# Two graph attention layers, the second eight-headed, over 32 graphs

A Trainium2 kernel in raw Bass, and a series of changes to it. Each change is traced through the code, then its result is given.

Five engine programs run the same software pipeline over 32 graphs. In step `2 * i + k` they start graph k + 2, project graph k + 1, attend over graph k and finish graph k − 1, with k counted from the pair that `i` selects. The first and last five steps are unrolled, and `Fori` covers the steps between, two per trip. Buffers made by `pair` alternate between two halves, `logits` and `e` are rings of four, and eight PSUM banks are shared by the stages. Only semaphores order the engines: compute counts grow by one per operation through `count`, and each DMA in a step adds 16 to the semaphore of its half, awaited through `dma_count`.

## The inputs

The reference program's inputs, by name, type and shape:

~~~text
x: float32 [32, 256, 256]
adj: float32 [32, 256, 256]
L0_gnn_W_fc: float32 [256, 256]
L0_gnn_b_fc: float32 [256]
L0_gnn_w_q: float32 [256, 1]
L0_gnn_b_q: float32 [1]
L0_gnn_w_k: float32 [256, 1]
L0_gnn_b_k: float32 [1]
L1_gnn_W_q: float32 [256, 256]
L1_gnn_b_q: float32 [256]
L1_gnn_W_k: float32 [256, 256]
L1_gnn_b_k: float32 [256]
L1_gnn_W_v: float32 [256, 256]
L1_gnn_b_v: float32 [256]
L1_gnn_w_g: float32 [512]
L1_gnn_b_g: float32 []
~~~

## The kernel

This version passes the check below.

~~~python
from contextlib import ExitStack
import concourse.bass as bass
from concourse import mybir
F32 = mybir.dt.float32
F32R = mybir.dt.float32r
ALU = mybir.AluOpType
ACT = mybir.ActivationFunctionType
P = 128
BATCH, NODES, FEAT = 32, 256, 256
HEADS = 8
HD = FEAT // HEADS
NT = NODES // P
FT = FEAT // P
GROUPS = HEADS // 4
STACK = 3 * HD
RING = 4
LAG = 2
NEG_BIG = -1e9
SLOPE = 0.01
EPS = 1e-9
SCALE = float(HD) ** -0.5
STACK_COPIES = 12
Q_HI, Q_LO, K_HI, K_LO = range(4)
STACK_PARTS = ((Q_HI, K_HI), (Q_LO, K_HI), (Q_HI, K_LO))
def build(nc, x, adj, W_fc, b_fc, w_q, b_q, w_k, b_k, W_q, b_q1, W_k, b_k1, W_v, b_v, w_g, b_g, out):
    ctx = ExitStack()
    with ctx:
        def sb(name, shape, dt=F32):
            return ctx.enter_context(nc.sbuf_tensor(name, shape, dt))
        def sem(name):
            return ctx.enter_context(nc.semaphore(name))
        def pair(name, shape, dt=F32):
            return [sb(f"{name}{i}", shape, dt) for i in range(2)]
        ident = sb("ident", [P, P])
        W0 = sb("W0", [P, FT, FEAT + 2])
        row_wq = sb("row_wq", [P, FEAT])
        row_wk = sb("row_wk", [P, FEAT])
        row_bfc = sb("row_bfc", [P, FEAT])
        row_bv = sb("row_bv", [P, FEAT])
        junk = sb("junk", [P, FEAT])
        dots = sb("dots", [P, 2])
        bqk = sb("bqk", [P, 2])
        qk_bias = sb("qk_bias", [P, NT, 2])
        bfc_col = sb("bfc_col", [P, FT])
        bq_raw = sb("bq_raw", [P, FT])
        bq_col = sb("bq_col", [P, FT])
        bk_col = sb("bk_col", [P, FT])
        wq_raw = sb("wq_raw", [P, FT, FEAT])
        wk_raw = sb("wk_raw", [P, FT, FEAT])
        wv_raw = sb("wv_raw", [P, FT, FEAT])
        wg_raw = sb("wg_raw", [P, 2, FT])
        bg_raw = sb("bg_raw", [P, 1])
        wq_s = sb("wq_s", [P, FT, FEAT])
        wv_s = sb("wv_s", [P, FT, FEAT + 2])
        wq_hi, wq_lo = sb("wq_hi", [P, FT, FEAT], F32R), sb("wq_lo", [P, FT, FEAT], F32R)
        wk_hi, wk_lo = sb("wk_hi", [P, FT, FEAT], F32R), sb("wk_lo", [P, FT, FEAT], F32R)
        wv_hi, wv_lo = sb("wv_hi", [P, FT, FEAT + 2], F32R), sb("wv_lo", [P, FT, FEAT + 2], F32R)
        ac_bias = sb("ac_bias", [P, NT, 2])
        eps_col = sb("eps_col", [P, 1])
        x_nat = pair("x_nat", [P, NT, FEAT])
        adj_nat = pair("adj_nat", [P, NT, NODES])
        xT = sb("xT", [P, FT, NODES])
        feat = sb("feat", [P, NT, FEAT])
        qk = sb("qk", [P, NT, 2])
        penalty = sb("penalty", [P, NT, NODES])
        masked = sb("masked", [P, NT, NODES])
        top0 = sb("top0", [P, NT])
        top0q = sb("top0q", [P, NT])
        top0s = sb("top0s", [P, NT])
        shift0 = sb("shift0", [P, NT])
        sloped = sb("sloped", [P, NT, NODES])
        leaky = sb("leaky", [P, NT, NODES])
        p0 = sb("p0", [P, NT, NODES])
        sum0 = sb("sum0", [P, NT])
        rec0 = sb("rec0", [P, NT])
        p0n = sb("p0n", [P, NT, NODES])
        p0T = sb("p0T", [P, NT, NODES])
        x1T = sb("x1T", [P, FT, NODES])
        x1_hi = sb("x1_hi", [P, FT, NODES], F32R)
        x1_lo = sb("x1_lo", [P, FT, NODES], F32R)
        logw = pair("logw", [P, NT, NODES])
        x1n = pair("x1n", [P, NT, FEAT])
        parts = sb("parts", [P, 4, GROUPS, NODES], F32R)
        q_hi, q_lo, k_hi, k_lo = (parts[:, n, :, :] for n in (Q_HI, Q_LO, K_HI, K_LO))
        stacks = pair("stacks", [P, 4, 2, GROUPS, NODES], F32R)
        V = pair("V", [P, NT, FEAT])
        ac = sb("ac", [P, NT, 2])
        bias = pair("bias", [P, NT, NODES])
        logits = sb("logits", [P, RING, NT, NODES])
        least = sb("least", [P, HEADS, NT])
        e = sb("e", [P, RING, NT, NODES])
        sums = pair("sums", [P, NT, HEADS])
        rec = sb("rec", [P, NT, HEADS])
        eT = sb("eT", [P, HEADS, NT, NODES])
        oT = sb("oT", [P, GROUPS, NODES])
        y = sb("y", [P, NT, FEAT])
        y_out = pair("y_out", [P, NT, FEAT])
        bank = [ctx.enter_context(nc.psum_tensor(f"bank{i}", [P, 512], F32)) for i in range(8)]
        A, B, S0, S1, T0, T1, O, ON = bank
        S, T = (S0, S1), (T0, T1)
        def halves(b):
            return b[:, :].rearrange("p (t n) -> p t n", t=2)
        s_w = sem("weights_loaded")
        s_ident0, s_ident = sem("ident_zeroed"), sem("ident_ready")
        s_w0, s_wsc, s_whi, s_wready = sem("w0_ready"), sem("weights_scaled"), sem("weights_hi"), sem("weights_ready")
        s_dots, s_cols, s_eps = sem("dots_ready"), sem("bias_columns_ready"), sem("eps_ready")
        x_in = [sem(f"x_loaded{i}") for i in range(2)]
        adj_in = [sem(f"adj_loaded{i}") for i in range(2)]
        xT_ps, xT_sb = sem("xT_made"), sem("xT_copied")
        feat_ps, feat_sb, qk_sb = sem("feat_made"), sem("feat_copied"), sem("qk_copied")
        krow_ps, penalty_sb, masked_sb = sem("krow_made"), sem("penalty_ready"), sem("masked_ready")
        shift_a, shift_b, shift_sb = sem("top0q_ready"), sem("top0s_ready"), sem("shift0_ready")
        sloped_sb = sem("sloped_ready")
        leaky_sb, p0_sb, rec0_sb, p0n_sb = sem("leaky_ready"), sem("p0_ready"), sem("rec0_ready"), sem("p0n_ready")
        p0T_ps, p0T_sb, av0_ps = sem("p0T_made"), sem("p0T_copied"), sem("x1_products_made")
        x1T_sb, x1hi_sb, x1lo_sb = sem("x1T_ready"), sem("x1_hi_ready"), sem("x1_lo_ready")
        x1n_ps, x1n_sb = sem("x1n_made"), sem("x1n_ready")
        q_ps, qhi_sb, qlo_sb = sem("q_made"), sem("q_hi_ready"), sem("q_lo_ready")
        k_ps, khi_sb, klo_sb = sem("k_made"), sem("k_hi_ready"), sem("k_lo_ready")
        stacked = [sem(f"parts_stacked{i}") for i in range(2)]
        v_ps, v_sb, ac_sb, crow_ps = sem("v_made"), sem("v_copied"), sem("ac_ready"), sem("crow_made")
        logw_sb, bias_sb = sem("logw_ready"), sem("bias_ready")
        scores_ps = sem("scores_made")
        logits_sb = sem("logits_ready")
        e_sb = sem("e_ready")
        eT_ps = sem("eT_made")
        eT_act = sem("eT_copied_by_scalar")
        eT_dve = sem("eT_copied_by_vector")
        av_ps, oT_sb = sem("values_made"), sem("oT_copied")
        on_ps, rec_sb, y_sb, yout_sb = sem("out_transposed"), sem("rec_ready"), sem("y_ready"), sem("y_out_ready")
        stored = [sem(f"out_stored{i}") for i in range(2)]
        dve_beat, pool_beat = sem("vector_has_waited"), sem("gpsimd_has_waited")
        def count(i, k, per=1, more=0):
            return i * (2 * per) + (k * per + more)
        def dma_count(i, k, dmas=1):
            return i * (16 * dmas) + 16 * dmas * (k // 2 + 1)
        def take_waits(engine, i, beat):
            if not isinstance(i, int):
                engine.sem_inc(beat, 1)
        def past(i, k, n):
            return not isinstance(i, int) or k >= n
        def over_graphs(engine, step):
            for k in (-3, -2, -1, 0, 1):
                step(0, k)
            pairs = (BATCH - 4) // 2
            with engine.Fori(1, pairs) as i:
                for k in (0, 1):
                    step(i, k)
            for k in range(2 * pairs, BATCH + 1):
                step(0, k)
        def stage(i, k):
            if not isinstance(i, int):
                return True, True, True, True
            return (k >= -2 and k + 2 < BATCH, k >= -1 and k + 1 < BATCH, 0 <= k < BATCH, k >= 1)
        block = ctx.enter_context(nc.Block())
        @block.sync
        def _(sp):
            def feat_rows(w):
                return w.rearrange("(t p) n -> p t n", p=P)
            def col(w):
                return w.rearrange("(t p) -> p t", p=P)
            def row(w):
                return w.partition_broadcast(P)
            loads = [
                (W0[:, :, 0:FEAT], feat_rows(W_fc)),
                (row_wq[:, :], row(w_q.rearrange("d o -> (d o)"))), (row_wk[:, :], row(w_k.rearrange("d o -> (d o)"))),
                (row_bfc[:, :], row(b_fc)), (row_bv[:, :], row(b_v)),
                (bqk[:, 0:1], row(b_q)), (bqk[:, 1:2], row(b_k)),
                (bfc_col[:, :], col(b_fc)), (bq_raw[:, :], col(b_q1)), (bk_col[:, :], col(b_k1)),
                (wq_raw[:, :, :], feat_rows(W_q)), (wk_raw[:, :, :], feat_rows(W_k)), (wv_raw[:, :, :], feat_rows(W_v)),
                (wg_raw[:, :, :], w_g.rearrange("(a t p) -> p a t", a=2, p=P)),
                (bg_raw[:, :], row(b_g)),
            ]
            assert len(loads) == LOADS
            with nc.allow_non_contiguous_dma(reason="bias columns"):
                for dst, src in loads:
                    sp.dma_start(dst, src).then_inc(s_w, 16)
            def stack(dst, done):
                for n, (a, b) in enumerate(STACK_PARTS):
                    for r in range(4):
                        d = dst[HD * n:HD * n + HD, r, :, :, :]
                        src = parts[HD * r:HD * r + HD, a:b + 1:b - a, :, :]
                        sp.dma_start(d.bitcast(F32), src.bitcast(F32)).then_inc(done, 16)
            def step(i, k):
                front, proj, heads, rest = stage(i, k)
                if not isinstance(i, int) or 0 <= k + 3 < BATCH:
                    b = i * 2 + (k + 3)
                    if past(i, k + 3, 2):
                        sp.wait_ge(xT_ps, count(i, k + 2))
                    sp.dma_start(x_nat[(k + 3) % 2][:, :, :],
                                 x[bass.ds(b, 1), :, :].rearrange("b (t p) n -> p (b t) n", p=P)).then_inc(x_in[(k + 3) % 2], 16)
                    if past(i, k + 3, 2):
                        sp.wait_ge(penalty_sb, count(i, k + 2))
                        sp.wait_ge(logw_sb, count(i, k + 2))
                    sp.dma_start(adj_nat[(k + 3) % 2][:, :, :],
                                 adj[bass.ds(b, 1), :, :].rearrange("b (t p) n -> p (b t) n", p=P)).then_inc(adj_in[(k + 3) % 2], 16)
                if proj:
                    sp.wait_ge(qlo_sb, count(i, k + 2))
                    sp.wait_ge(qhi_sb, count(i, k + 2))
                    sp.wait_ge(klo_sb, count(i, k + 2))
                    sp.wait_ge(khi_sb, count(i, k + 2))
                    stack(stacks[(k + 1) % 2], stacked[(k + 1) % 2])
                if rest:
                    sp.wait_ge(yout_sb, count(i, k))
                    sp.dma_start(out[bass.ds(i * 2 + (k - 1), 1), :, :].rearrange("b (t p) n -> p (b t) n", p=P),
                                 y_out[(k - 1) % 2][:, :, :]).then_inc(stored[(k - 1) % 2], 16)
            over_graphs(sp, step)
            for half in stored:
                sp.wait_ge(half, 16 * BATCH // 2)
        @block.gpsimd
        def _(pool):
            nc.gpsimd.memset(ident[:, :], 0.0).then_inc(s_ident0, 1)
            nc.gpsimd.memset(eps_col[:, :], EPS).then_inc(s_eps, 1)
            nc.gpsimd.memset(ac_bias[:, :, :], 0.0).then_inc(s_eps, 1)
            pool.wait_ge(s_ident0, 1)
            nc.gpsimd.affine_select(out=ident[:, :], in_=ident[:, :], compare_op=ALU.not_equal, fill=1.0,
                                    base=0, pattern=[[-1, P]], channel_multiplier=1).then_inc(s_ident, 1)
            def step(i, k):
                front, proj, heads, rest = stage(i, k)
                if front:
                    if past(i, k + 2, 1):
                        pool.wait_ge(masked_sb, count(i, k + 2))
                    pool.wait_ge(adj_in[k % 2], dma_count(i, k + 2))
                    take_waits(pool, i, pool_beat)
                    nc.gpsimd.tensor_scalar(penalty[:, :, :], adj_nat[k % 2][:, :, :], -1.0, -NEG_BIG,
                                            ALU.add, ALU.mult).then_inc(penalty_sb, 1)
                if rest:
                    pool.wait_ge(y_sb, count(i, k))
                    pool.wait_ge(x1n_sb, count(i, k))
                    if past(i, k - 1, 2):
                        pool.wait_ge(stored[k % 2], dma_count(i, k - 2))
                    nc.gpsimd.tensor_tensor(y_out[(k - 1) % 2][:, :, :], y[:, :, :], x1n[(k - 1) % 2][:, :, :],
                                            ALU.add).then_inc(yout_sb, 1)
                if front:
                    pool.wait_ge(masked_sb, count(i, k + 3))
                    pool.wait_ge(qk_sb, count(i, k + 3))
                    take_waits(pool, i, pool_beat)
                    for t in range(NT):
                        op = nc.gpsimd.tensor_scalar(sloped[:, t, :], masked[:, t, :], qk[:, t, 0:1], SLOPE, ALU.add, ALU.mult)
                    op.then_inc(sloped_sb, 1)
                    if past(i, k + 2, 1):
                        pool.wait_ge(p0T_ps, count(i, k + 2))
                    pool.wait_ge(rec0_sb, count(i, k + 3))
                    pool.wait_ge(p0_sb, count(i, k + 3))
                    take_waits(pool, i, pool_beat)
                    for t in range(NT):
                        op = nc.gpsimd.tensor_scalar(p0n[:, t, :], p0[:, t, :], rec0[:, t:t + 1], None, ALU.mult)
                    op.then_inc(p0n_sb, 1)
                    pool.wait_ge(x1T_sb, count(i, k + 3))
                    take_waits(pool, i, pool_beat)
                    nc.gpsimd.tensor_copy(x1_hi[:, :, :], x1T[:, :, :]).then_inc(x1hi_sb, 1)
                    pool.wait_ge(x1hi_sb, count(i, k + 3))
                    nc.gpsimd.tensor_tensor(x1_lo[:, :, :], x1T[:, :, :], x1_hi[:, :, :].bitcast(F32),
                                            ALU.subtract).then_inc(x1lo_sb, 1)
            over_graphs(pool, step)
        @block.scalar
        def _(act):
            nc.scalar.preload_act_table_set("natural_log_exp_and_others")
            act.wait_ge(s_w, 16 * LOADS)
            nc.scalar.mul(wq_s[:, :, :], wq_raw[:, :, :], -SCALE).then_inc(s_wsc, 1)
            nc.scalar.mul(bq_col[:, :], bq_raw[:, :], -SCALE).then_inc(s_cols, 1)
            nc.scalar.copy(wv_s[:, :, 0:FEAT], wv_raw[:, :, :]).then_inc(s_wsc, 1)
            nc.scalar.mul(wv_s[:, :, FEAT:FEAT + 2], wg_raw[:, :, :].rearrange("p a t -> p t a"), -1.0).then_inc(s_wsc, 1)
            act.wait_ge(s_eps, 2)
            for t in range(NT):
                op = nc.scalar.mul(ac_bias[:, t, 0:1], bg_raw[:, :], -1.0)
            op.then_inc(s_cols, 1)
            act.wait_ge(s_wsc, 3)
            nc.scalar.copy(wq_hi[:, :, :], wq_s[:, :, :]).then_inc(s_whi, 1)
            nc.scalar.copy(wk_hi[:, :, :], wk_raw[:, :, :]).then_inc(s_whi, 1)
            nc.scalar.copy(wv_hi[:, :, :], wv_s[:, :, :]).then_inc(s_whi, 1)
            act.wait_ge(s_cols, 3)
            def exps(i, k, h):
                act.wait_ge(logits_sb, count(i, k, HEADS, h + 1))
                if past(i, k, 1) or h >= RING:
                    act.wait_ge(eT_ps, count(i, k, HEADS, h + 1 - RING))
                for t in range(NT):
                    op = nc.scalar.activation(e[:, h % RING, t, :], logits[:, h % RING, t, :], ACT.Exp,
                                              bias=least[:, h, t:t + 1], scale=-1.0, accum_out=sums[k % 2][:, t, h:h + 1])
                op.then_inc(e_sb, 1)
            def copy_eT(i, k, h):
                act.wait_ge(eT_ps, count(i, k, HEADS, h + 1))
                nc.scalar.copy(eT[:, h, :, :], halves(T[h % 2])).then_inc(eT_act, 1)
            def copy_oT(i, k, g):
                act.wait_ge(av_ps, count(i, k, GROUPS, g + 1))
                if g == 0 and past(i, k, 1):
                    act.wait_ge(on_ps, count(i, k))
                nc.scalar.copy(oT[:, g, :], halves(O)[:, g, :]).then_inc(oT_sb, 1)
            def step(i, k):
                front, proj, heads, rest = stage(i, k)
                if rest:
                    copy_oT(i, k - 1, 1)
                if front:
                    act.wait_ge(xT_ps, count(i, k + 3))
                    nc.scalar.copy(xT[:, :, :], halves(A)).then_inc(xT_sb, 1)
                if heads:
                    exps(i, k, 0)
                if proj:
                    act.wait_ge(q_ps, count(i, k + 2))
                    for g in range(GROUPS):
                        op = nc.scalar.activation(q_hi[:, g, :], halves(B)[:, g, :], ACT.Identity, bias=bq_col[:, g:g + 1])
                    op.then_inc(qhi_sb, 1)
                if heads:
                    exps(i, k, 1)
                if front:
                    act.wait_ge(feat_ps, count(i, k + 3))
                    for t, half in enumerate((A, B)):
                        op = nc.scalar.copy(feat[:, t, :], half[:, 0:FEAT])
                    op.then_inc(feat_sb, 1)
                if heads:
                    copy_eT(i, k, 0)
                    exps(i, k, 2)
                if proj:
                    act.wait_ge(k_ps, count(i, k + 2))
                    for g in range(GROUPS):
                        op = nc.scalar.activation(k_hi[:, g, :], halves(B)[:, g, :], ACT.Identity, bias=bk_col[:, g:g + 1])
                    op.then_inc(khi_sb, 1)
                if heads:
                    exps(i, k, 3)
                if heads:
                    copy_eT(i, k, 2)
                    exps(i, k, 4)
                if front:
                    act.wait_ge(shift_sb, count(i, k + 3))
                    act.wait_ge(leaky_sb, count(i, k + 3))
                    for t in range(NT):
                        op = nc.scalar.activation(p0[:, t, :], leaky[:, t, :], ACT.Exp, bias=shift0[:, t:t + 1],
                                                  accum_out=sum0[:, t:t + 1])
                    op.then_inc(p0_sb, 1)
                if heads:
                    exps(i, k, 5)
                if proj:
                    act.wait_ge(v_ps, count(i, k + 2))
                    for t, half in enumerate((A, B)):
                        op = nc.scalar.copy(V[(k + 1) % 2][:, t, :], half[:, 0:FEAT])
                    op.then_inc(v_sb, 1)
                if heads:
                    copy_eT(i, k, 4)
                    exps(i, k, 6)
                    copy_oT(i, k, 0)
                    exps(i, k, 7)
                if front:
                    act.wait_ge(adj_in[k % 2], dma_count(i, k + 2))
                    if past(i, k + 2, 2):
                        act.wait_ge(bias_sb, count(i, k + 1))
                    nc.scalar.activation(logw[k % 2][:, :, :], adj_nat[k % 2][:, :, :], ACT.Ln,
                                         bias=eps_col[:, 0:1]).then_inc(logw_sb, 1)
                if heads:
                    copy_eT(i, k, 6)
            over_graphs(act, step)
        @block.vector
        def _(dve):
            dve.wait_ge(s_w, 16 * LOADS)
            for n, row_w in enumerate((row_wq, row_wk)):
                for t in range(FT):
                    nc.vector.tensor_tensor_reduce(junk[:, :], W0[:, t, 0:FEAT], row_w[:, :], 1.0, 0.0, ALU.mult,
                                                   ALU.add, W0[:, t, FEAT + n:FEAT + n + 1]).then_inc(s_w0, 1)
                    dve.wait_ge(s_w0, 3 * n + t + 1)
                nc.vector.tensor_tensor_reduce(junk[:, :], row_bfc[:, :], row_w[:, :], 1.0, 0.0, ALU.mult, ALU.add,
                                               dots[:, n:n + 1]).then_inc(s_w0, 1)
                dve.wait_ge(s_w0, 3 * n + 3)
            for t in range(NT):
                op = nc.vector.tensor_tensor(qk_bias[:, t, :], dots[:, :], bqk[:, :], ALU.add)
            op.then_inc(s_cols, 1)
            dve.wait_ge(s_whi, 3)
            nc.vector.tensor_tensor(wq_lo[:, :, :], wq_s[:, :, :], wq_hi[:, :, :].bitcast(F32), ALU.subtract).then_inc(s_wready, 1)
            nc.vector.tensor_tensor(wk_lo[:, :, :], wk_raw[:, :, :], wk_hi[:, :, :].bitcast(F32), ALU.subtract).then_inc(s_wready, 1)
            nc.vector.tensor_tensor(wv_lo[:, :, :], wv_s[:, :, :], wv_hi[:, :, :].bitcast(F32), ALU.subtract).then_inc(s_wready, 1)
            dve.wait_ge(s_cols, 3)
            def add_bias(i, k, h):
                if h == 0:
                    dve.wait_ge(bias_sb, count(i, k + 1))
                if past(i, k, 1) or h >= RING:
                    dve.wait_ge(e_sb, count(i, k, HEADS, h + 1 - RING))
                dve.wait_ge(scores_ps, count(i, k, HEADS, h + 1))
                take_waits(dve, i, dve_beat)
                for t in range(NT):
                    op = nc.vector.tensor_tensor_reduce(logits[:, h % RING, t, :], halves(S[h % 2])[:, t, :], bias[k % 2][:, t, :],
                                                        1.0, 3.0e38, ALU.add, ALU.min, least[:, h, t:t + 1])
                op.then_inc(logits_sb, 1)
            def copy_eT(i, k, h):
                dve.wait_ge(eT_ps, count(i, k, HEADS, h + 1))
                nc.vector.tensor_copy(eT[:, h, :, :], halves(T[h % 2])).then_inc(eT_dve, 1)
            def step(i, k):
                front, proj, heads, rest = stage(i, k)
                if rest:
                    dve.wait_ge(e_sb, count(i, k, HEADS))
                    nc.vector.reciprocal(rec[:, :, :], sums[(k - 1) % 2][:, :, :]).then_inc(rec_sb, 1)
                if heads:
                    add_bias(i, k, 0)
                    add_bias(i, k, 1)
                if proj:
                    dve.wait_ge(qhi_sb, count(i, k + 2))
                    for g in range(GROUPS):
                        op = nc.vector.scalar_tensor_tensor(q_lo[:, g, :], halves(B)[:, g, :], bq_col[:, g:g + 1],
                                                            q_hi[:, g, :].bitcast(F32), ALU.add, ALU.subtract)
                    op.then_inc(qlo_sb, 1)
                if heads:
                    add_bias(i, k, 2)
                if front:
                    dve.wait_ge(feat_sb, count(i, k + 3))
                    for t, half in enumerate((A, B)):
                        op = nc.vector.tensor_tensor(qk[:, t, :], half[:, FEAT:FEAT + 2], qk_bias[:, t, :], ALU.add)
                    op.then_inc(qk_sb, 1)
                if rest:
                    dve.wait_ge(on_ps, count(i, k))
                    dve.wait_ge(rec_sb, count(i, k))
                    if past(i, k - 1, 1):
                        dve.wait_ge(yout_sb, count(i, k - 1))
                    nc.vector.tensor_tensor(
                        y[:, :, :].rearrange("p t (h e) -> p (t h) e", e=HD), ON[:, :].rearrange("p (th e) -> p th e", e=HD),
                        rec[:, :, :].rearrange("p t h -> p (t h)").unsqueeze(2).to_broadcast([P, NT * HEADS, HD]),
                        ALU.mult).then_inc(y_sb, 1)
                if heads:
                    add_bias(i, k, 3)
                    copy_eT(i, k, 1)
                if proj:
                    dve.wait_ge(khi_sb, count(i, k + 2))
                    for g in range(GROUPS):
                        op = nc.vector.scalar_tensor_tensor(k_lo[:, g, :], halves(B)[:, g, :], bk_col[:, g:g + 1],
                                                            k_hi[:, g, :].bitcast(F32), ALU.add, ALU.subtract)
                    op.then_inc(klo_sb, 1)
                if front:
                    dve.wait_ge(krow_ps, count(i, k + 3))
                    dve.wait_ge(penalty_sb, count(i, k + 3))
                    take_waits(dve, i, dve_beat)
                    for t in range(NT):
                        op = nc.vector.tensor_tensor_reduce(masked[:, t, :], A[:, 0:NODES], penalty[:, t, :], 1.0, -3.0e38,
                                                            ALU.add, ALU.max, top0[:, t:t + 1])
                    op.then_inc(masked_sb, 1)
                    dve.wait_ge(masked_sb, count(i, k + 3))
                    dve.wait_ge(qk_sb, count(i, k + 3))
                    nc.vector.tensor_tensor(top0q[:, :], top0[:, :], qk[:, :, 0], ALU.add).then_inc(shift_a, 1)
                if heads:
                    add_bias(i, k, 4)
                if front:
                    dve.wait_ge(shift_a, count(i, k + 3))
                    nc.vector.tensor_scalar(top0s[:, :], top0q[:, :], -SLOPE, None, ALU.mult).then_inc(shift_b, 1)
                    dve.wait_ge(shift_b, count(i, k + 3))
                    nc.vector.scalar_tensor_tensor(shift0[:, :], top0q[:, :], -1.0, top0s[:, :],
                                                   ALU.mult, ALU.min).then_inc(shift_sb, 1)
                    dve.wait_ge(sloped_sb, count(i, k + 3))
                    for t in range(NT):
                        op = nc.vector.scalar_tensor_tensor(leaky[:, t, :], masked[:, t, :], qk[:, t, 0:1], sloped[:, t, :],
                                                            ALU.add, ALU.max)
                    op.then_inc(leaky_sb, 1)
                if heads:
                    copy_eT(i, k, 3)
                    add_bias(i, k, 5)
                if front:
                    dve.wait_ge(p0_sb, count(i, k + 3))
                    nc.vector.reciprocal(rec0[:, :], sum0[:, :]).then_inc(rec0_sb, 1)
                if heads:
                    add_bias(i, k, 6)
                if proj:
                    dve.wait_ge(v_sb, count(i, k + 2))
                    for t, half in enumerate((A, B)):
                        op = nc.vector.tensor_tensor(ac[:, t, :], half[:, FEAT:FEAT + 2], ac_bias[:, t, :], ALU.add)
                    op.then_inc(ac_sb, 1)
                if heads:
                    copy_eT(i, k, 5)
                    add_bias(i, k, 7)
                if proj:
                    dve.wait_ge(crow_ps, count(i, k + 2))
                    dve.wait_ge(logw_sb, count(i, k + 2))
                    for t in range(NT):
                        op = nc.vector.scalar_tensor_tensor(bias[(k + 1) % 2][:, t, :], logw[(k + 1) % 2][:, t, :], ac[:, t, 0:1],
                                                            A[:, 0:NODES], ALU.subtract, ALU.add, reverse0=True)
                    op.then_inc(bias_sb, 1)
                if front:
                    dve.wait_ge(p0T_ps, count(i, k + 3))
                    nc.vector.tensor_copy(p0T[:, :, :], halves(B)).then_inc(p0T_sb, 1)
                if heads:
                    copy_eT(i, k, 7)
                if proj:
                    dve.wait_ge(x1n_ps, count(i, k + 2))
                    if past(i, k + 1, 2):
                        dve.wait_ge(yout_sb, count(i, k))
                    for t in range(NT):
                        op = nc.vector.tensor_tensor(x1n[(k + 1) % 2][:, t, :], halves(B)[:, t, :], row_bv[:, :], ALU.add)
                    op.then_inc(x1n_sb, 1)
                if front:
                    dve.wait_ge(av0_ps, count(i, k + 3))
                    if past(i, k + 2, 1):
                        dve.wait_ge(x1lo_sb, count(i, k + 2))
                    for t in range(FT):
                        op = nc.vector.scalar_tensor_tensor(x1T[:, t, :], halves(A)[:, t, :], bfc_col[:, t:t + 1],
                                                            xT[:, t, :], ALU.add, ALU.add)
                    op.then_inc(x1T_sb, 1)
            over_graphs(dve, step)
        @block.tensor
        def _(pe):
            pe.wait_ge(s_ident, 1)
            pe.wait_ge(s_w0, 6)
            pe.wait_ge(s_wready, 3)
            def split_product(dst, left, right, t0, t1):
                terms = [(left[a], right[b], c) for c in range(FT) for a, b in ((0, 0), (0, 1), (1, 0))]
                for n, (l, r, c) in enumerate(terms):
                    op = pe.matmul(dst, l[:, c, t0], r[:, c, t1], start=(n == 0), stop=(n == len(terms) - 1))
                return op
            def scores(i, k, h):
                if h == 0:
                    pe.wait_ge(stacked[k % 2], dma_count(i, k, STACK_COPIES))
                if past(i, k, 1) or h >= 2:
                    pe.wait_ge(logits_sb, count(i, k, HEADS, h - 1))
                for t in range(NT):
                    op = pe.matmul(halves(S[h % 2])[:, t, :], stacks[k % 2][0:STACK, h % 4, 0, h // 4, P * t:P * t + P],
                                   stacks[k % 2][0:STACK, h % 4, 1, h // 4, :], start=True, stop=True)
                op.then_inc(scores_ps, 1)
            def transposes(i, k, h):
                pe.wait_ge(e_sb, count(i, k, HEADS, h + 1))
                if past(i, k, 1) or h >= 2:
                    pe.wait_ge((eT_act, eT_dve)[h % 2], count(i, k, HEADS // 2, h // 2))
                for j in range(NT):
                    for t in range(NT):
                        op = pe.transpose(halves(T[h % 2])[:, j, P * t:P * t + P], e[:, h % RING, t, P * j:P * j + P], ident[:, :])
                op.then_inc(eT_ps, 1)
            def values(i, k, g):
                pe.wait_ge(eT_act, count(i, k, HEADS // 2, 2 * g + 2))
                pe.wait_ge(eT_dve, count(i, k, HEADS // 2, 2 * g + 2))
                if g == 0 and past(i, k, 1):
                    pe.wait_ge(oT_sb, count(i, k, GROUPS))
                for j in range(NT):
                    for r in range(4):
                        h = 4 * g + r
                        op = pe.matmul(halves(O)[HD * r:HD * r + HD, g, :], V[k % 2][:, j, HD * h:HD * h + HD], eT[:, h, j, :],
                                       start=(j == 0), stop=(j == NT - 1), tile_position=(0, HD * r))
                op.then_inc(av_ps, 1)
            def step(i, k):
                front, proj, heads, rest = stage(i, k)
                if heads:
                    scores(i, k, 0)
                if rest:
                    values(i, k - 1, 1)
                if front:
                    pe.wait_ge(x_in[k % 2], dma_count(i, k + 2))
                    if past(i, k + 2, 1):
                        pe.wait_ge(x1T_sb, count(i, k + 2))
                    for c in range(FT):
                        for t in range(NT):
                            op = pe.transpose(halves(A)[:, c, P * t:P * t + P], x_nat[k % 2][:, t, P * c:P * c + P], ident[:, :])
                    op.then_inc(xT_ps, 1)
                if heads:
                    scores(i, k, 1)
                if proj:
                    pe.wait_ge(x1lo_sb, count(i, k + 2))
                    pe.wait_ge(x1hi_sb, count(i, k + 2))
                    if past(i, k + 1, 1):
                        pe.wait_ge(x1n_sb, count(i, k + 1))
                    for g in range(GROUPS):
                        op = split_product(halves(B)[:, g, :], (wq_hi, wq_lo), (x1_hi, x1_lo), slice(P * g, P * g + P), slice(0, NODES))
                    op.then_inc(q_ps, 1)
                if heads:
                    scores(i, k, 2)
                if rest:
                    pe.wait_ge(oT_sb, count(i, k, GROUPS))
                    if past(i, k - 1, 1):
                        pe.wait_ge(y_sb, count(i, k - 1))
                    for t in range(NT):
                        for g in range(GROUPS):
                            op = pe.transpose(halves(ON)[:, t, P * g:P * g + P], oT[:, g, P * t:P * t + P], ident[:, :])
                    op.then_inc(on_ps, 1)
                if heads:
                    transposes(i, k, 0)
                if front:
                    pe.wait_ge(xT_sb, count(i, k + 3))
                    if proj:
                        pe.wait_ge(qlo_sb, count(i, k + 2))
                    for t, half in enumerate((A, B)):
                        for c in range(FT):
                            op = pe.matmul(half[:, 0:FEAT + 2], xT[:, c, P * t:P * t + P], W0[:, c, :], start=(c == 0), stop=(c == FT - 1))
                    op.then_inc(feat_ps, 1)
                if heads:
                    scores(i, k, 3)
                    transposes(i, k, 1)
                if proj:
                    pe.wait_ge(qlo_sb, count(i, k + 2))
                    if front:
                        pe.wait_ge(qk_sb, count(i, k + 3))
                    for g in range(GROUPS):
                        op = split_product(halves(B)[:, g, :], (wk_hi, wk_lo), (x1_hi, x1_lo), slice(P * g, P * g + P), slice(0, NODES))
                    op.then_inc(k_ps, 1)
                if front:
                    pe.wait_ge(qk_sb, count(i, k + 3))
                    for t in range(NT):
                        op = pe.transpose(A[:, P * t:P * t + P], qk[:, t, 1:2].to_broadcast([P, P]), ident[:, :])
                    op.then_inc(krow_ps, 1)
                if heads:
                    scores(i, k, 4)
                    transposes(i, k, 2)
                    scores(i, k, 5)
                    transposes(i, k, 3)
                if proj:
                    pe.wait_ge(klo_sb, count(i, k + 2))
                    if front:
                        pe.wait_ge(masked_sb, count(i, k + 3))
                    for t, half in enumerate((A, B)):
                        op = split_product(half[:, 0:FEAT + 2], (x1_hi, x1_lo), (wv_hi, wv_lo), slice(P * t, P * t + P), slice(0, FEAT + 2))
                    op.then_inc(v_ps, 1)
                if heads:
                    scores(i, k, 6)
                    transposes(i, k, 4)
                    values(i, k, 0)
                if proj:
                    pe.wait_ge(ac_sb, count(i, k + 2))
                    for t in range(NT):
                        op = pe.transpose(A[:, P * t:P * t + P], ac[:, t, 1:2].to_broadcast([P, P]), ident[:, :])
                    op.then_inc(crow_ps, 1)
                if front:
                    pe.wait_ge(p0n_sb, count(i, k + 3))
                    if proj:
                        pe.wait_ge(ac_sb, count(i, k + 2))
                    for j in range(NT):
                        for t in range(NT):
                            op = pe.transpose(halves(B)[:, j, P * t:P * t + P], p0n[:, t, P * j:P * j + P], ident[:, :])
                    op.then_inc(p0T_ps, 1)
                if heads:
                    scores(i, k, 7)
                    transposes(i, k, 5)
                if proj:
                    if front:
                        pe.wait_ge(p0T_sb, count(i, k + 3))
                    else:
                        pe.wait_ge(ac_sb, count(i, k + 2))
                    for t in range(NT):
                        for c in range(FT):
                            op = pe.transpose(halves(B)[:, t, P * c:P * c + P], x1T[:, c, P * t:P * t + P], ident[:, :])
                    op.then_inc(x1n_ps, 1)
                if heads:
                    transposes(i, k, 6)
                if front:
                    pe.wait_ge(p0T_sb, count(i, k + 3))
                    if proj:
                        pe.wait_ge(bias_sb, count(i, k + 2))
                    for c in range(FT):
                        for j in range(NT):
                            op = pe.matmul(halves(A)[:, c, :], feat[:, j, P * c:P * c + P], p0T[:, j, :], start=(j == 0), stop=(j == NT - 1))
                    op.then_inc(av0_ps, 1)
                if heads:
                    transposes(i, k, 7)
            over_graphs(pe, step)
LOADS = 15
_INS = ["x", "adj", "L0_gnn_W_fc", "L0_gnn_b_fc", "L0_gnn_w_q", "L0_gnn_b_q", "L0_gnn_w_k", "L0_gnn_b_k",
        "L1_gnn_W_q", "L1_gnn_b_q", "L1_gnn_W_k", "L1_gnn_b_k", "L1_gnn_W_v", "L1_gnn_b_v", "L1_gnn_w_g", "L1_gnn_b_g"]
def kernel(**inputs):
    import numpy as np
    import concourse.bacc as bacc
    from concourse.bass_utils import run_bass_kernel_spmd
    nc = bacc.Bacc("TRN2", target_bir_lowering=False, num_devices=1)
    arrays, args = {}, []
    for name in _INS:
        a = np.ascontiguousarray(inputs[name]).reshape(np.shape(inputs[name]) or (1,))
        arrays[f"in_{name}"] = a
        args.append(nc.dram_tensor(f"in_{name}", a.shape, F32, kind="ExternalInput").ap())
    args.append(nc.dram_tensor("out", (BATCH, NODES, FEAT), F32, kind="ExternalOutput").ap())
    build(nc, *args)
    r = run_bass_kernel_spmd(nc, [arrays], core_ids=[0])
    return r.results[0]["out"]
~~~

## The check

Each version is built for the chip and then run in the instruction-level simulator with its race detector on. The run must end, and the outputs must be finite and agree with the reference within bounds. A version can fail by a data race (a PSUM bank conflict among them), a semaphore race, a deadlock, NaN or inf, wrong values, a read of memory that it has not written, or a refusal by the build. The simulator fills memory that was never written with NaN and refuses most reads of bytes that still belong to an earlier tile.

## Change 1, to the kernel above

~~~diff
--- before.py
+++ after.py
@@ -20,8 +20,6 @@
 EPS = 1e-9
 SCALE = float(HD) ** -0.5
 STACK_COPIES = 12
-Q_HI, Q_LO, K_HI, K_LO = range(4)
-STACK_PARTS = ((Q_HI, K_HI), (Q_LO, K_HI), (Q_HI, K_LO))
 def build(nc, x, adj, W_fc, b_fc, w_q, b_q, w_k, b_k, W_q, b_q1, W_k, b_k1, W_v, b_v, w_g, b_g, out):
     ctx = ExitStack()
     with ctx:
@@ -80,9 +78,10 @@
         x1_lo = sb("x1_lo", [P, FT, NODES], F32R)
         logw = pair("logw", [P, NT, NODES])
         x1n = pair("x1n", [P, NT, FEAT])
-        parts = sb("parts", [P, 4, GROUPS, NODES], F32R)
-        q_hi, q_lo, k_hi, k_lo = (parts[:, n, :, :] for n in (Q_HI, Q_LO, K_HI, K_LO))
-        stacks = pair("stacks", [P, 4, 2, GROUPS, NODES], F32R)
+        q_hi, q_lo = sb("q_hi", [P, GROUPS, NODES], F32R), sb("q_lo", [P, GROUPS, NODES], F32R)
+        k_hi, k_lo = sb("k_hi", [P, GROUPS, NODES], F32R), sb("k_lo", [P, GROUPS, NODES], F32R)
+        q_stack = pair("q_stack", [P, HEADS, NODES], F32R)
+        k_stack = pair("k_stack", [P, HEADS, NODES], F32R)
         V = pair("V", [P, NT, FEAT])
         ac = sb("ac", [P, NT, 2])
         bias = pair("bias", [P, NT, NODES])
@@ -117,7 +116,8 @@
         x1n_ps, x1n_sb = sem("x1n_made"), sem("x1n_ready")
         q_ps, qhi_sb, qlo_sb = sem("q_made"), sem("q_hi_ready"), sem("q_lo_ready")
         k_ps, khi_sb, klo_sb = sem("k_made"), sem("k_hi_ready"), sem("k_lo_ready")
-        stacked = [sem(f"parts_stacked{i}") for i in range(2)]
+        q_in = [sem(f"q_stacked{i}") for i in range(2)]
+        k_in = [sem(f"k_stacked{i}") for i in range(2)]
         v_ps, v_sb, ac_sb, crow_ps = sem("v_made"), sem("v_copied"), sem("ac_ready"), sem("crow_made")
         logw_sb, bias_sb = sem("logw_ready"), sem("bias_ready")
         scores_ps = sem("scores_made")
@@ -175,12 +175,11 @@
             with nc.allow_non_contiguous_dma(reason="bias columns"):
                 for dst, src in loads:
                     sp.dma_start(dst, src).then_inc(s_w, 16)
-            def stack(dst, done):
-                for n, (a, b) in enumerate(STACK_PARTS):
+            def stack(dst, parts, done):
+                for n, part in enumerate(parts):
                     for r in range(4):
-                        d = dst[HD * n:HD * n + HD, r, :, :, :]
-                        src = parts[HD * r:HD * r + HD, a:b + 1:b - a, :, :]
-                        sp.dma_start(d.bitcast(F32), src.bitcast(F32)).then_inc(done, 16)
+                        d = dst[HD * n:HD * n + HD, :, :].rearrange("p (g r) n -> p g r n", r=4)[:, :, r, :]
+                        sp.dma_start(d.bitcast(F32), part[HD * r:HD * r + HD, :, :].bitcast(F32)).then_inc(done, 16)
             def step(i, k):
                 front, proj, heads, rest = stage(i, k)
                 if not isinstance(i, int) or 0 <= k + 3 < BATCH:
@@ -197,9 +196,10 @@
                 if proj:
                     sp.wait_ge(qlo_sb, count(i, k + 2))
                     sp.wait_ge(qhi_sb, count(i, k + 2))
+                    stack(q_stack[(k + 1) % 2], (q_hi, q_lo, q_hi), q_in[(k + 1) % 2])
                     sp.wait_ge(klo_sb, count(i, k + 2))
                     sp.wait_ge(khi_sb, count(i, k + 2))
-                    stack(stacks[(k + 1) % 2], stacked[(k + 1) % 2])
+                    stack(k_stack[(k + 1) % 2], (k_hi, k_hi, k_lo), k_in[(k + 1) % 2])
                 if rest:
                     sp.wait_ge(yout_sb, count(i, k))
                     sp.dma_start(out[bass.ds(i * 2 + (k - 1), 1), :, :].rearrange("b (t p) n -> p (b t) n", p=P),
@@ -255,7 +255,6 @@
             over_graphs(pool, step)
         @block.scalar
         def _(act):
-            nc.scalar.preload_act_table_set("natural_log_exp_and_others")
             act.wait_ge(s_w, 16 * LOADS)
             nc.scalar.mul(wq_s[:, :, :], wq_raw[:, :, :], -SCALE).then_inc(s_wsc, 1)
             nc.scalar.mul(bq_col[:, :], bq_raw[:, :], -SCALE).then_inc(s_cols, 1)
@@ -500,12 +499,13 @@
                 return op
             def scores(i, k, h):
                 if h == 0:
-                    pe.wait_ge(stacked[k % 2], dma_count(i, k, STACK_COPIES))
+                    pe.wait_ge(q_in[k % 2], dma_count(i, k, STACK_COPIES))
+                    pe.wait_ge(k_in[k % 2], dma_count(i, k, STACK_COPIES))
                 if past(i, k, 1) or h >= 2:
                     pe.wait_ge(logits_sb, count(i, k, HEADS, h - 1))
                 for t in range(NT):
-                    op = pe.matmul(halves(S[h % 2])[:, t, :], stacks[k % 2][0:STACK, h % 4, 0, h // 4, P * t:P * t + P],
-                                   stacks[k % 2][0:STACK, h % 4, 1, h // 4, :], start=True, stop=True)
+                    op = pe.matmul(halves(S[h % 2])[:, t, :], q_stack[k % 2][0:STACK, h, P * t:P * t + P],
+                                   k_stack[k % 2][0:STACK, h, :], start=True, stop=True)
                 op.then_inc(scores_ps, 1)
             def transposes(i, k, h):
                 pe.wait_ge(e_sb, count(i, k, HEADS, h + 1))
~~~

The combined `parts` and `stacks` buffers become separate `q_hi`, `q_lo`, `k_hi`, `k_lo`, `q_stack` and `k_stack`, copied in two groups counted by `q_in` and `k_in`, and the activation-table preload is removed. Two things are to be checked: whether `q_in` and `k_in` reach the counts awaited in `scores` only after all their copies land, and whether each `q_stack` half is refilled only after its last reader finishes.

Write g for `2 * i + k`. Each `stack` call makes 3 × 4 = 12 copies of 16 counts, so one graph adds 192 to its half of `q_in` and of `k_in`. `scores` awaits `dma_count(i, k, STACK_COPIES)` on both, 192 · (g // 2 + 1), which is the sum of all copies so far on that half. Copies for graph g + 2, next on that half, start in step g + 1 behind `sp.wait_ge(qlo_sb, count(i, k + 2))`. That `q_lo` derives from a q product which the tensor engine issues after this very wait. No later copy can stand in for a missing one, so all 12 must have landed.

In step g the sync engine refills `q_stack[(k + 1) % 2]`, last read by the score matmuls of graph g − 1. It first waits for `q_lo` of graph g + 1. The vector engine writes that after head 7's `add_bias` of step g − 1, which waited for `scores_ps` at 8 · g, the last score product of graph g − 1. The refill finds no reader left. The removed preload raises no semaphore, and by the Trainium skill's page "ScalarE: Activation LUTs" a compiler pass puts a table load before every activation that needs one.

Verdict: it passes the check.

Result: the version passed the check.

## Change 2, to the kernel above

~~~diff
--- before.py
+++ after.py
@@ -228,7 +228,7 @@
                     pool.wait_ge(y_sb, count(i, k))
                     pool.wait_ge(x1n_sb, count(i, k))
                     if past(i, k - 1, 2):
-                        pool.wait_ge(stored[k % 2], dma_count(i, k - 2))
+                        pool.wait_ge(stored[(k - 1) % 2], dma_count(i, k - 3))
                     nc.gpsimd.tensor_tensor(y_out[(k - 1) % 2][:, :, :], y[:, :, :], x1n[(k - 1) % 2][:, :, :],
                                             ALU.add).then_inc(yout_sb, 1)
                 if front:
~~~

Before writing `y_out[(k - 1) % 2]`, GpSimd now waits on `stored[(k - 1) % 2]` at `dma_count(i, k - 3)` instead of `stored[k % 2]` at `dma_count(i, k - 2)`. Two things are to be checked: whether that count stands for the last store out of the same half in both unrolled and `Fori` steps, and whether no later store can raise that semaphore before the wait passes.

Write g for `2 * i + k`. The step writes graph g − 1 into `y_out[(k - 1) % 2]`, and the store that last read this half is graph g − 3's, counted on `stored[(k - 1) % 2]`. Unrolled step k = 28 awaits `dma_count(0, 25)`, 16 · 13 = 208 on `stored[1]`, and graph 25 is the thirteenth odd graph. In `Fori`, i = 1 and k = 1 gives 16 on `stored[0]`, graph 0's store. With k = 0 it gives 0 on `stored[1]`, where `y_out[1]` is written for the first time. Step 1 skips the wait and writes a fresh `y_out[0]`. The count names the right store in every case.

The next store on that semaphore is graph g − 1's, behind `sp.wait_ge(yout_sb, count(i, k))`. `yout_sb` reaches g only through this step's add, which stands after the wait. The awaited value is thus the whole sum of the stores issued on that half, so every engine of graph g − 3's store must have posted.

Verdict: it passes the check.

Result: the version passed the check.

## Change 3, on top of change 1

~~~diff
--- before.py
+++ after.py
@@ -20,6 +20,8 @@
 EPS = 1e-9
 SCALE = float(HD) ** -0.5
 STACK_COPIES = 12
+Q_HI, Q_LO, K_HI, K_LO = range(4)
+STACK_PARTS = ((Q_HI, K_HI), (Q_LO, K_HI), (Q_HI, K_LO))
 def build(nc, x, adj, W_fc, b_fc, w_q, b_q, w_k, b_k, W_q, b_q1, W_k, b_k1, W_v, b_v, w_g, b_g, out):
     ctx = ExitStack()
     with ctx:
@@ -228,7 +230,7 @@
                     pool.wait_ge(y_sb, count(i, k))
                     pool.wait_ge(x1n_sb, count(i, k))
                     if past(i, k - 1, 2):
-                        pool.wait_ge(stored[k % 2], dma_count(i, k - 2))
+                        pool.wait_ge(stored[(k - 1) % 2], dma_count(i, k - 3))
                     nc.gpsimd.tensor_tensor(y_out[(k - 1) % 2][:, :, :], y[:, :, :], x1n[(k - 1) % 2][:, :, :],
                                             ALU.add).then_inc(yout_sb, 1)
                 if front:
~~~

The constants `Q_HI` to `K_LO` and `STACK_PARTS` return, and GpSimd's wait before writing `y_out` moves to `stored[(k - 1) % 2]` at `dma_count(i, k - 3)`. Two things are to be checked: whether the restored names leave what `stack` and `scores` build unaltered, and whether the new wait passes only after the previous store from `y_out[(k - 1) % 2]` has finished reading.

In the version it starts from, `stack(dst, parts, done)` loops over its own argument, called with `(q_hi, q_lo, q_hi)` and `(k_hi, k_hi, k_lo)`. `scores` indexes `q_stack` and `k_stack` by `h`. Neither function names `Q_HI` to `K_LO` or `STACK_PARTS`, and the tensors `q_hi` to `k_lo` differ from those constants in case. `STACK_COPIES` stays 12, matching 3 × 4 copies per call. The restored lines are plain integers and tuples, and the copies and matmuls are built as they were.

With g for `2 * i + k`, the add writes graph g − 1, and its half was last stored for graph g − 3. `dma_count(i, k - 3)` is 16 per store on that half through graph g − 3; step k = 32 awaits 240 on `stored[1]`, the fifteen odd graphs up to 29. Graph g − 1's own store waits for `yout_sb` at g, raised by the add behind this wait. Nothing but the earlier stores can supply the count, and a store that has posted all 16 has read its source.

Verdict: it passes the check.

Result: the version passed the check.

## Change 4, on top of change 1

~~~diff
--- before.py
+++ after.py
@@ -228,7 +228,7 @@
                     pool.wait_ge(y_sb, count(i, k))
                     pool.wait_ge(x1n_sb, count(i, k))
                     if past(i, k - 1, 2):
-                        pool.wait_ge(stored[k % 2], dma_count(i, k - 2))
+                        pool.wait_ge(stored[(k - 1) % 2], dma_count(i, k - 3))
                     nc.gpsimd.tensor_tensor(y_out[(k - 1) % 2][:, :, :], y[:, :, :], x1n[(k - 1) % 2][:, :, :],
                                             ALU.add).then_inc(yout_sb, 1)
                 if front:
~~~

GpSimd's wait before the add into `y_out[(k - 1) % 2]` now names `stored[(k - 1) % 2]` with `dma_count(i, k - 3)`, in place of the other half's semaphore with `dma_count(i, k - 2)`. Two things are to be checked: whether the wait holds the add until graph `k - 3`'s store is complete, and whether `dma_count` gives a correct, reachable value where `k - 3` is negative inside `Fori`.

The add in step g = `2 * i + k` overwrites the half that graph g − 3's store read, and the sync engine counts that store on `stored[(k - 1) % 2]`. The following store on the same semaphore is graph g − 1's. It starts behind `sp.wait_ge(yout_sb, count(i, k))`, and `yout_sb` reaches g only when this add finishes. While GpSimd waits, no store after graph g − 3 has been issued on that semaphore, so the count is reached only when every part of that store has posted.

Inside `Fori`, k = 0 makes `k - 3` equal −3, and Python's −3 // 2 is −2, so the value is 16 · i − 16 on `stored[1]`. At i = 1 that is 0, and `y_out[1]` has had no writer. At i = 2 it is 16, graph 1's store; at i = 13 it is 192, the twelve odd graphs through 23. With k = 1, −2 // 2 is −1 and the value is 16 · i on `stored[0]`: 16 at i = 1, graph 0's store. Each value is 16 per store on that half through graph g − 3, and the old wait needed graph g − 2's store, which the sync engine issues later, so each can be reached.

Verdict: it passes the check.

Result: the version passed the check.

## Change 5, to the kernel above

~~~diff
--- before.py
+++ after.py
@@ -255,7 +255,6 @@
             over_graphs(pool, step)
         @block.scalar
         def _(act):
-            nc.scalar.preload_act_table_set("natural_log_exp_and_others")
             act.wait_ge(s_w, 16 * LOADS)
             nc.scalar.mul(wq_s[:, :, :], wq_raw[:, :, :], -SCALE).then_inc(s_wsc, 1)
             nc.scalar.mul(bq_col[:, :], bq_raw[:, :], -SCALE).then_inc(s_cols, 1)
~~~

The explicit `preload_act_table_set("natural_log_exp_and_others")` call at the head of the scalar block is removed. Two things are to be checked: whether every `Exp`, `Ln`, `Identity` and copy on the scalar engine still runs with a table set that holds its function, and whether no wait or semaphore count in the scalar block depends on the removed instruction.

The scalar block uses `ACT.Exp` in `exps` and for `p0`, `ACT.Ln` for `logw`, `ACT.Identity` for `q_hi` and `k_hi`, and otherwise `nc.scalar.copy` and `nc.scalar.mul`. The Trainium skill's page "ScalarE: Activation LUTs" states that a compiler pass puts a table load before every activation that needs one, and that cheap functions such as copy and identity are in every set. Those loads do not rest on the explicit call, so each function meets a set that holds it. A switch costs time and copies only table contents.

The removed line carries no `.then_inc` and names no tensor. The wait that now comes first, `act.wait_ge(s_w, 16 * LOADS)`, needs 240, which the 15 loads supply. `s_wsc` is awaited at 3 and raised by the writes of `wq_s` and the two of `wv_s`. `s_cols` gets its 3 from `bq_col`, `ac_bias` and the vector engine's `qk_bias`, and `s_whi` its 3 from the `_hi` copies. Every count keeps all its increments.

Verdict: it passes the check.

Result: the version passed the check.

## Change 6, on top of change 4

~~~diff
--- before.py
+++ after.py
@@ -128,7 +128,7 @@
         eT_dve = sem("eT_copied_by_vector")
         av_ps, oT_sb = sem("values_made"), sem("oT_copied")
         on_ps, rec_sb, y_sb, yout_sb = sem("out_transposed"), sem("rec_ready"), sem("y_ready"), sem("y_out_ready")
-        stored = [sem(f"out_stored{i}") for i in range(2)]
+        stored = sem("out_stored")
         dve_beat, pool_beat = sem("vector_has_waited"), sem("gpsimd_has_waited")
         def count(i, k, per=1, more=0):
             return i * (2 * per) + (k * per + more)
@@ -203,10 +203,9 @@
                 if rest:
                     sp.wait_ge(yout_sb, count(i, k))
                     sp.dma_start(out[bass.ds(i * 2 + (k - 1), 1), :, :].rearrange("b (t p) n -> p (b t) n", p=P),
-                                 y_out[(k - 1) % 2][:, :, :]).then_inc(stored[(k - 1) % 2], 16)
+                                 y_out[(k - 1) % 2][:, :, :]).then_inc(stored, 16)
             over_graphs(sp, step)
-            for half in stored:
-                sp.wait_ge(half, 16 * BATCH // 2)
+            sp.wait_ge(stored, 16 * BATCH)
         @block.gpsimd
         def _(pool):
             nc.gpsimd.memset(ident[:, :], 0.0).then_inc(s_ident0, 1)
@@ -228,7 +227,7 @@
                     pool.wait_ge(y_sb, count(i, k))
                     pool.wait_ge(x1n_sb, count(i, k))
                     if past(i, k - 1, 2):
-                        pool.wait_ge(stored[(k - 1) % 2], dma_count(i, k - 3))
+                        pool.wait_ge(stored, count(i, k - 2, 16))
                     nc.gpsimd.tensor_tensor(y_out[(k - 1) % 2][:, :, :], y[:, :, :], x1n[(k - 1) % 2][:, :, :],
                                             ALU.add).then_inc(yout_sb, 1)
                 if front:
~~~

The two `stored` semaphores become one, raised by every output store, awaited by GpSimd at `count(i, k - 2, 16)` and at the end by the sync engine at `16 * BATCH`. Two things are to be checked: whether the final wait covers every store, and whether GpSimd's count can be reached only when the earlier store from `y_out[(k - 1) % 2]` has fully completed.

Steps 1 to 32 each issue one output store, for graphs 0 to 31, and each store adds 16 to `stored`. The sum is 32 · 16, which is `16 * BATCH`. The sync engine's last wait needs every one of those increments, so it covers every store.

At step k = 32 GpSimd is to write graph 31 into `y_out[1]`, last read by graph 29's store, the thirtieth. It awaits `count(0, 30, 16)`, thirty times 16. By then its add of step 31 has raised `yout_sb` to 31, which is the sync engine's only wait in step 31 before graph 30's store, so two stores may be in flight on one semaphore. The Trainium skill's page "DMA: Bandwidth & Descriptors" says a 128-partition transfer runs on 16 engines that finish independently, each posting its own increment. With 29 stores landed, four engines done with both stores, eight with graph 29's only and four with neither give 8 + 8 = 16. The wait passes while four engines may still be reading graph 29 from `y_out[1]`, and the add overwrites it.

Verdict: it fails with a semaphore race.

Result: the version failed with a semaphore race.

~~~text
SemaphoreRace: Pool (I-577) waits for semaphore $166 out_stored >= 480, which can be met by SP (I-371) (incremented it to 480) and also by SP (I-373) (incremented it to 496): on hardware the wait may pass after either.
~~~
